# A change to a kernel

A Trainium2 kernel in raw Bass. Each change is traced through the code before it is run; then its result is given, and at the end why.

## The inputs

From the reference program:

~~~python
kernel_name = 'mk_adaln_ffn_d2_seqx_r4_b8ac17'
~~~

The reference program's inputs, by name, type and shape:

~~~text
x: float32 [32, 64, 512]
itok_B_1_198: int32 [32]
itok_B_0_7: int32 [32]
fside_8xS_0: float32 [8, 64]
L0_cond_weights: float32 [200, 64, 64]
L0_ffn_W_r: float32 [8, 512]
L0_ffn_b_r: float32 [8]
L0_ffn_W1: float32 [2048, 512]
L0_ffn_b1: float32 [2048]
L0_ffn_W2: float32 [512, 2048]
L0_ffn_b2: float32 [512]
L0_ffn_A1: float32 [8, 8, 512]
L0_ffn_B1: float32 [8, 2048, 8]
L0_ffn_A2: float32 [8, 8, 2048]
L0_ffn_B2: float32 [8, 512, 8]
L1_cond_weights: float32 [8, 64, 64]
L1_ffn_gate_w: float32 [512, 8]
L1_ffn_w_gate: float32 [8, 512, 352]
L1_ffn_w_up: float32 [8, 512, 352]
L1_ffn_w_down: float32 [8, 352, 512]
L1_ffn_sw_gate: float32 [512, 704]
L1_ffn_sw_up: float32 [512, 704]
L1_ffn_sw_down: float32 [704, 512]
~~~

## The kernel

This version passes the check below. Parts that the changes do not touch are left out, as marked.

~~~python
from contextlib import ExitStack
import concourse.bass as bass
from concourse import mybir
F32 = mybir.dt.float32
F32R = mybir.dt.float32r
BF16 = mybir.dt.bfloat16
I32 = mybir.dt.int32
ALU = mybir.AluOpType
ACT = mybir.ActivationFunctionType
AX = mybir.AxisListType
P = 128
D = 512
DC = D // P
SEQ = 64
E = 8
SUP = 512
TPS = SUP // P
LORA_SCALE = 2.0
def adaln_ffn(nc, x, itok0, itok1, side, cond0, router0, router0_b, w1b, b1, b2, b2s,
              cond1, gate1, wgu1, wdn1, sgu1, sdn1, out):
    N = x.shape[0]
    J = N // P
    NS = N // SUP
    FT = w1b.shape[0]
    ER = router0.shape[1] - E
    assert ER % E == 0
    STEPS = NS * FT
    H1 = wdn1.shape[1]
    HC = -(-H1 // P)
    HP = sdn1.shape[0]
    SH = -(-HP // P)
# ... lines 32 to 43 left out
    scr = lambda name, shape, dt=F32: nc.dram_tensor(name, shape, dt, kind="Internal").ap()
# ... lines 45 to 49 left out
    x1_d = scr("x1_d", (N, D))
    with ExitStack() as top:
        def sem(name):
            return top.enter_context(nc.semaphore(name))
        def tensors(stack):
            return lambda name, shape, dt=F32: stack.enter_context(nc.sbuf_tensor(name, shape, dt))
        psum = lambda name, shape, dt=F32: top.enter_context(nc.psum_tensor(name, shape, dt))
        ps_h = psum("ps_h", [P, 2, SUP])
        ps_y = psum("ps_y", [P, TPS, D])
        ps_u = psum("ps_u", [P, 2, SUP])
        sb = tensors(top)
        ident = sb("ident", [P, P])
        zero16 = sb("zero16", [P, SUP], BF16)
# ... lines 63 to 67 left out
        cw1 = sb("cw1", [P, J, SEQ])
        side_col = sb("side_col", [P, J])
        bdq = [sb(f"bdq{u}", [P, TPS, P]) for u in range(2)]
        it_row = [sb(f"it_row{k}", [1, 2 * J], I32) for k in range(2)]
        l0 = ExitStack()
# ... lines 73 to 81 stand in the diff
                             for u in range(2)])
        w_raw = [sb(f"w_raw{u}", [P, WROW]) for u in range(2)]
        w_hl = [sb(f"w_hl{u}", [P, 2 * WT], F32R) for u in range(2)]
# ... lines 85 to 87 left out
        bias1 = sb("bias1", [P, FT])
# ... lines 89 to 98 left out
        sb = tensors(prep)
# ... lines 100 to 114 left out
        sb = tensors(mainp)
# ... lines 116 to 121 left out
        xres = sb("xres", [P, TPS, D])
# ... lines 123 to 133 left out
        sb = tensors(l1)
        acc = sb("acc", [P, J, D])
        gate_raw = sb("gate_raw", [P, DC, E])
        gate_hl = sb("gate_hl", [P, DC, 2, E], F32R)
        lg1 = sb("lg1", [P, J, 2, E])
        q1 = {n: sb(f"q1_{n}", [P, J, E]) for n in ("l", "p", "q", "oh0", "oh1")}
        c1 = {n: sb(f"c1_{n}", [P, J]) for n in ("m", "s")}
# ... lines 141 to 160 left out
        w1k_hi = sb("w1k_hi", [P, 2, J], F32R)
        w1k_lo = sb("w1k_lo", [P, 2, J])
        slot_tok = sb("slot_tok", [P, ETAB], I32)
# ... lines 164 to 169 stand in the diff
        oh = tensors(slots)
        oh_lane = oh("oh_lane", [P, J, P], F32R)
        oh_vals = oh("oh_vals", [P, J, 3, ETAB], F32R)
# ... lines 173 to 177 left out
        xc = sb("xc", [P, TPS, D])
        xs_hi = [sb(f"xs_hi{u}", [P, DC, SUP], F32R) for u in range(2)]
        xs_lo = [sb(f"xs_lo{u}", [P, DC, SUP], F32R) for u in range(2)]
# ... lines 181 to 190 left out
        sb = tensors(routed)
# ... lines 192 to 224 left out
        z_ok = sem("z_ok")
# ... lines 226 to 249 left out
        x1_st = sem("x1_st")
        a_done = sem("a_done")
        z_done = sem("z_done")
# ... lines 253 to 257 left out
        d_done = sem("d_done")
        z2_ok = sem("z2_ok")
        y_done = sem("y_done")
        y_read = sem("y_read")
        y_moved = sem("y_moved")
        x_summed = sem("x_summed")
        ech = sem("ech")
        xb_done = sem("xb_done")
        l0_over = sem("l0_over")
        cw1_in = [sem(f"cw1_in{h}") for h in range(2)]
        gate_in = sem("gate_in")
        gate_done = sem("gate_done")
        acc_in = [sem(f"acc_in{s}") for s in range(NS)]
        bdq_zero = sem("bdq_zero")
        bdq_done = sem("bdq_done")
        c1_done = sem("c1_done")
        xc_done = sem("xc_done")
        xc_st = sem("xc_st")
        xt1_done = sem("xt1_done")
        xs_hi_done = sem("xs_hi_done")
        xs_lo_done = sem("xs_lo_done")
        lg1_done = sem("lg1_done")
        lgt1_cp = sem("lgt1_cp")
        lgt1_done = sem("lgt1_done")
        lg1_read = sem("lg1_read")
# ... lines 283 to 295 left out
        s_in = [sem(f"s_in{u}") for u in range(2)]
        s_hi_done = sem("s_hi_done")
        sg_lo_done = [sem(f"sg_lo_done{u}") for u in range(2)]
        sd_lo_done = sem("sd_lo_done")
# ... lines 300 to 328 left out
        def opened(eng, *sems, by=1):
            for which in sems:
                eng.sem_inc(which, by)
        def leave(eng, which):
            eng.drain().then_inc(which, 1)
        def through(eng, which, count):
            leave(eng, which)
            eng.wait_ge(which, count)
# ... lines 337 to 342 stand in the diff
            k = q if s == 0 else q + TPS
# ... lines 344 to 349 stand in the diff
            kept = (w2_hi, w2_lo)[n - 2]
            return kept[:, KEEP:KEEP + DC, :], kept[:, KEEP + DC:FT, :]
        def half_of(k):
            return slice(k * J // 2, (k + 1) * J // 2)
        def mask_bank(s, k):
            return ps_y[:, 2 * s + k, :] if s < 2 else ps_u[:, k, :]
        def u1_bank(n):
            return ps_h[:, n % 2, :] if n < NS - 1 else ps_u[:, 1, :]
        def rho_bank(k):
            return ps_u[0:J // 2, 1, 0:P] if k else ps_y[0:J // 2, TPS - 1, 0:P]
# ... lines 360 to 363 left out
        def shared_halves(n):
            raw = s_raw[n % 2]
            if n < DC:
                return sg_hi[:, n], sg_lo[:, n], raw[:]
            q = 2 * (n - DC)
            return tuple(t[:, q:q + 2, :].rearrange("p q n -> p (q n)") for t in (sd_hi, sd_lo)) + (raw[:, 0:2 * D],)
        def load_block(eng, n, j, h, landed):
            at = (n * TPS + j) * 2 + h
            b = eng.value_load(it_row[0][0:1, at:at + 1], min_val=0, max_val=cond0.shape[0] // SEQ - 1)
            eng.dma_start(bd[h * SEQ:(h + 1) * SEQ, n * TPS + j, h * SEQ:(h + 1) * SEQ],
                          cond0[bass.ds(b * SEQ, SEQ), :]).then_inc(landed, 16)
# ... lines 375 to 384 left out
        def _(sp):
# ... lines 386 to 427 left out
            def load_w1s(i):
                u = i % 2
                if i < FT + 2:
                    sp.wait_ge(w1_st[u], 16 * (FT // 2))
                sp.wait_ge(d_done, i)
                sp.wait_ge(h1_done, i + 1)
                sp.dma_start(w_hl[u][:].bitcast(F32), w1s_d[i % FT]).then_inc(w1s_in[u], 16)
            def load_acc(n):
                sp.dma_start(acc[:, n * TPS:(n + 1) * TPS, :],
# ... lines 437 to 448 stand in the diff
            load_w1(3)
            for n in range(2, NS):
# ... lines 451 to 455 left out
            for s in range(NS):
                for f in range(FT):
                    nxt = s * FT + f + 2
                    if 4 <= nxt < FT:
                        load_w1(nxt)
                    if s == 0 and f >= 2:
# ... lines 462 to 467 stand in the diff
                        sp.wait_ge(wrow_st, 32)
                    if s and f == 1:
# ... lines 470 to 474 left out
                    if f == XRES_AT:
                        sp.wait_ge(x1_st, 16 + 16 * s)
                    if XRES_AT <= f < XRES_AT + TPS:
                        load_xres(s, f - XRES_AT)
                    if s and s + 1 < NS:
                        if f == XT_AT:
                            sp.wait_ge(g_done, 2 + s * FT)
                            load_weights(s + 1)
                            sp.wait_ge(xt_st[(s + 1) % 2], 32)
                        if XT_AT <= f < XT_AT + 2 * DC:
# ... lines 485 to 493 stand in the diff
            zero32 = zero16[:].bitcast(F32)
            for dst in (xc_d, out):
                for h in range(2):
# ... lines 497 to 503 stand in the diff
                sp.dma_start(xc_d[s * SUP:(s + 1) * SUP, :].rearrange("(j p) n -> p j n", p=P), xc[:])\
                    .then_inc(xc_st, 16)
# ... lines 506 to 515 left out
            sp.wait_ge(sd_lo_done, SH // 2)
            sp.wait_ge(xt1_done, DC * NS)
            sp.wait_ge(xc_st, 16 * NS)
            sp.wait_ge(xs_lo_done, DC * NS)
            sp.wait_ge(oh_mm, 2)
            load_expert(0)
            def store_acc(s):
                sp.wait_ge(sy_read, (s + 1) * TPS)
                sp.dma_start(out[s * SUP:(s + 1) * SUP, :].rearrange("(j p) n -> p j n", p=P),
                             acc[:, s * TPS:(s + 1) * TPS, :]).then_inc(out_st, 16)
# ... lines 526 to 533 left out
        def _(pool):
# ... lines 535 to 557 left out
            def low_w1(i, u):
# ... lines 559 to 561 left out
                nc.gpsimd.tensor_tensor(w_hl[u][:, WT + ER:2 * WT], w_raw[u][:, 0:WT - ER],
                                        w_hl[u][:, 0:WT - ER].bitcast(F32), ALU.subtract).then_inc(w1_lo_done, 1)
# ... lines 564 to 568 left out
            pool.wait_ge(g_done, 2 + (NS - 1) * FT)
            def load_s(n):
                u = n % 2
                if n < DC:
                    for k in range(2):
                        pool.dma_start(s_raw[u][:, k * HP:(k + 1) * HP],
                                       sgu1[n * P:(n + 1) * P, k * HP:(k + 1) * HP]).then_inc(s_in[u], 16)
                else:
                    q = 2 * (n - DC)
                    pool.dma_start(s_raw[u][:, 0:D], sdn1[q * P:(q + 1) * P, :]).then_inc(s_in[u], 16)
                    if q + 1 < FULL:
                        pool.dma_start(s_raw[u][:, D:2 * D], sdn1[(q + 1) * P:(q + 2) * P, :]).then_inc(s_in[u], 16)
                    else:
                        for k in range(2):
                            pool.dma_start(s_raw[u][k * HALF:(k + 1) * HALF, D:2 * D], sdn1[FULL * P:HP, :])\
# ... lines 584 to 614 stand in the diff
                    last = nc.gpsimd.tensor_tensor(oh_vals[:, :, n, :], oh_tile[:],
                                                   val[:, k, :].unsqueeze(2).to_broadcast([P, J, ETAB]), ALU.mult)
                last.then_inc(oh_vals_ok, 1)
# ... lines 618 to 625 left out
            def scatter_add(t):
# ... lines 627 to 631 left out
                pool.indirect_dma_start(out=out, in_=yt[t % 4][:], in_offset=None,
                                        out_offset=bass.IndirectOffsetOnAxis(ap=slot_tok[:, t:t + 1], axis=0),
                                        compute_op=ALU.add).then_inc(y_st, 16)
# ... lines 635 to 674 left out
        def _(act):
# ... lines 676 to 705 left out
            def logits_and_u1(n):
                act.wait_ge(u1_done, n + 1)
                act.wait_ge(lgt_done, n)
                rows = u1_bank(n)
# ... lines 710 to 716 left out
            def masks(s):
                for k, m in enumerate((m_base, m_step)):
                    act.wait_ge(mt_done, 2 * s + k + 1)
                    nc.scalar.copy(m[:, s * SUP:(s + 1) * SUP], mask_bank(s, k)).then_inc(mt_read, 1)
            def rho_rows(k):
                act.wait_ge(w01t_done, k + 1)
                nc.scalar.copy(rho_t[k][:], rho_bank(k)).then_inc(wt_sb, 1)
# ... lines 724 to 735 left out
            nc.scalar.activation(h0[0][:], zero16[:], ACT.Gelu_apprx_tanh).then_inc(warm, 1)
# ... lines 737 to 739 left out
            masks(0)
            act.wait_ge(wrow_st, 16)
# ... lines 742 to 747 stand in the diff
                nc.scalar.activation(h0[u][:], ps_h[:, u, :], ACT.Gelu_apprx_tanh, bias=bias1[:, f:f + 1])\
                    .then_inc(h0_done, 1)
            def gelu_second(i, f, u):
                act.wait_ge(z_done, i + 3)
                act.wait_ge(g1_done, i + 1)
                nc.scalar.activation(h1[u][:], ps_h[:, u, :], ACT.Gelu_apprx_tanh, bias=bias1[:, f:f + 1])\
# ... lines 754 to 775 left out
            def move_sums(s):
                for j, t in enumerate(zf):
                    jj = s * TPS + j
                    act.wait_ge(y_done, 1 + jj + 1)
                    nc.scalar.activation(t[:], ps_y[:, j, :], ACT.Copy, scale=w01[:, 0, jj:jj + 1])\
                        .then_inc(y_moved, 1)
            for s in range(1, NS):
                for f in range(FT):
                    if s == 1 and f == 1:
                        rho_rows(1)
# ... lines 786 to 816 stand in the diff
                    i = s * SH + q
                    if i:
                        act.wait_ge(mul_done, i)
                    act.wait_ge(gu_done, i + 1)
                    if shared_tile(q) < FULL:
                        nc.scalar.activation(sh_s[:], ps_h[:, q % 2, :], ACT.Silu).then_inc(sil_done, 1)
                    else:
                        for k in range(2):
                            nc.scalar.activation(sh_s[k * HALF:(k + 1) * HALF, :], ps_h[0:HALF, q % 2, :], ACT.Silu)
                        nc.scalar.copy(sh_u[:], ps_h[HALF:P, q % 2, :]).then_inc(sil_done, 1)
# ... lines 827 to 836 left out
            def x_high(t, first=False):
                act.wait_ge(xgt_done, t + 1)
                nc.scalar.copy(xg_hi[:].rearrange("p c n -> p (c n)"), ps_u[:, 0, :]).then_inc(xg_hi_done, 1)
                if not first:
                    act.wait_ge(xg_lo_done, t)
                nc.scalar.copy(xg_f[:], ps_u[:, 0, :]).then_inc(xg_f_done, 1)
# ... lines 843 to 885 left out
        def _(dve):
# ... lines 887 to 968 left out
            def place_z(n):
                s, k = n // 2, n % 2
                z, cols = (z_base, z_step)[k][:, s % 2, :], slice(s * SUP, (s + 1) * SUP)
                dve.wait_ge(mt_read, n + 1)
                dve.wait_ge(u1_read, s + 1)
                link(tt(zf[k][:], u1t[:, cols], (m_base, m_step)[k][:, cols], ALU.mult))
                link(nc.vector.tensor_copy(z, zf[k][:]))
                tt(z[ER:P], zf[k][ER:P, :], z[ER:P].bitcast(F32), ALU.subtract).then_inc(z_ok, 1)
# ... lines 977 to 999 left out
            def hidden_tile(i, v, u, sums=None):
                n = i * G_OPS
                dve.wait_ge(h1_done, i + 3)
                tt(h1[u][:], h1[u][:], wb[:, v, :], ALU.mult).then_inc(gch, 1)
                dve.wait_ge(h0_done, i + 1)
                dve.wait_ge(gch, n + 1)
                tt(h0[u][:], h0[u][:], h1[u][:], ALU.add).then_inc(gch, 1)
                dve.wait_ge(d_done, i + 1)
                dve.wait_ge(gch, n + 2)
                nc.vector.tensor_copy(g_hi[u][:], h0[u][:]).then_inc(gch, 1)
                dve.wait_ge(gch, n + 3)
                tt(g_lo[u][:], h0[u][:], g_hi[u][:].bitcast(F32), ALU.subtract).then_inc(g_done, 1)
                if sums is not None:
                    add_sums(sums, range(TPS // 2, TPS))
                nc.vector.tensor_copy(g1_hi[u][:], h1[u][:]).then_inc(gch, 1)
                dve.wait_ge(gch, n + 4)
                tt(g1_lo[u][:], h1[u][:], g1_hi[u][:].bitcast(F32), ALU.subtract).then_inc(g1_done, 1)
            def bias_rows(s):
                dve.wait_ge(xres_in, (s + 1) * 16 * TPS)
                for j in range(TPS):
                    jj = s * TPS + j
                    last = nc.vector.scalar_tensor_tensor(out=xres[:, j, :], in0=b2_rows[:], scalar=wsum[:, jj:jj + 1],
                                                          in1=xres[:, j, :], op0=ALU.mult, op1=ALU.add)
                last.then_inc(xb_done, 1)
            def low_rank(s):
                dve.wait_ge(d_done, 2 + (s + 1) * FT)
                cols = slice(s * SUP, (s + 1) * SUP)
                tt(zz[:], ps_u[:, 0, :], m_base[:, cols], ALU.mult).then_inc(ech, 1)
                tt(zq[:], ps_u[:, 1, :], m_step[:, cols], ALU.mult).then_inc(ech, 1)
                dve.wait_ge(ech, s * 4 + 2)
                tt(zz[:], zz[:], zq[:], ALU.add).then_inc(ech, 1)
                dve.wait_ge(ech, s * 4 + 3)
                dve.wait_ge(y_done, 1 + s * TPS)
                nc.vector.tensor_copy(z2_hi[:], zz[:]).then_inc(ech, 1)
                dve.wait_ge(ech, s * 4 + 4)
                tt(z2_lo[:], zz[:], z2_hi[:].bitcast(F32), ALU.subtract).then_inc(z2_ok, 1)
            def add_moved(s):
                for j, t in enumerate(zf):
                    dve.wait_ge(y_moved, s * 2 + j + 1)
                    tt(xres[:, j, :], t[:], xres[:, j, :], ALU.add).then_inc(x_summed, 1)
            def add_sums(s, js):
                dve.wait_ge(xb_done, s + 1)
                for j in js:
                    jj = s * TPS + j
# ... lines 1044 to 1049 stand in the diff
                if s == 0:
                    for f in range(FT):
                        hidden_tile(f, v, f % 2)
# ... lines 1053 to 1055 left out
                        if f + 2 < FT:
# ... lines 1057 to 1064 left out
                        if f in (5, 9):
                            place_z(2 + f // 9)
                else:
                    if s + 1 < NS:
                        spread_masks(s + 1, [m[:] for m in mexp_next])
# ... lines 1070 to 1120 stand in the diff
                    below_max(q1, c1, lg1[:], None, r1_max)
                    shares(q1, c1, r1_exp)
                choose(q1, c1, k, w1k[:, k, :])
                if k == 1:
                    tt(mask16[:], q1["oh0"][:], q1["oh1"][:], ALU.add).then_inc(mask_ok, 1)
            def count_tokens():
                nc.vector.tensor_scalar(tok_f[:], tok_id[:], float(N), None, ALU.subtract)
                dve.wait_ge(cnt_done, 1)
                tot = ps_u[:, 0, P:2 * P].rearrange("p (j e) -> p j e", e=E)
                link(nc.vector.tensor_copy(rank[:], ps_u[:, 0, 0:P].rearrange("p (j e) -> p j e", e=E)))
# ... lines 1131 to 1196 left out
            def slot_lists():
# ... lines 1198 to 1200 left out
                tt(slot_w[:], ps_u[:, 1, 2 * ETAB:3 * ETAB], slot_w[:], ALU.add).then_inc(slot_ok, 1)
            def split_expert(e, u, k):
# ... lines 1203 to 1206 left out
                if k == 0:
                    for c in range(DC):
                        last = nc.vector.tensor_copy(eg_hi[:, u, c], raw_g[:, c])
                    last.then_inc(e_ch, 1)
                elif k == 1:
                    dve.wait_ge(e_ch, 2 * e + 1)
                    for c in range(DC):
                        tt(eg_lo[:, u, c], raw_g[:, c], eg_hi[:, u, c].bitcast(F32), ALU.subtract)
                elif k == 2:
# ... lines 1216 to 1218 left out
                else:
                    dve.wait_ge(e_ch, 2 * e + 2)
                    for c in range(full):
# ... lines 1222 to 1240 stand in the diff
                    dve.wait_ge(sil_done, i + 1)
                    if i:
                        dve.wait_ge(slo_done, i)
                    if o < FULL:
                        tt(sh_g[:], sh_s[:], ps_y[:, q % 2, :], ALU.mult).then_inc(mul_done, 1)
                    else:
# ... lines 1247 to 1252 stand in the diff
                    dve.wait_ge(shi_done, i + 1)
                    if o < FULL:
                        tt(sh_lo[:, o, :], sh_g[:], sh_hi[:, o, :].bitcast(F32), ALU.subtract).then_inc(slo_done, 1)
                    else:
                        tt(sh_hi[HALF:P, o, :], sh_g[HALF:P, :], sh_hi[HALF:P, o, :].bitcast(F32), ALU.subtract)\
                            .then_inc(slo_done, 1)
                    if rows_step_after_gate_up(s, q):
                        rows_step(*rows_step_after_gate_up(s, q))
# ... lines 1261 to 1270 left out
                for j in range(TPS):
                    dve.wait_ge(sy_done, s * TPS + j + 1)
                    a = acc[:, s * TPS + j, :]
                    tt(a, ps_y[:, 2 + j % 2, :], a, ALU.add).then_inc(sy_read, 1)
# ... lines 1275 to 1291 left out
        def _(pe):
            mm = nc.tensor.matmul
            def logit_rows(n):
                pe.wait_ge(lgt_cp, n + 1)
                pe.wait_ge(lu_done, n)
                for j in range(TPS):
                    at = lgt_at(n, j)
                    last = nc.tensor.transpose(ps_u[:, 0, at:at + 2 * E], lg_t[:, j * P:(j + 1) * P],
                                               ident[0:2 * E, 0:2 * E])
                last.then_inc(lgt_done, 1)
            def keep_warm(bank, count):
                for _ in range(count):
                    mm(bank, zero16[:, 0:P], zero16[:], start=True, stop=True)
# ... lines 1305 to 1309 left out
            def cond_x(n, between=None):
# ... lines 1311 to 1316 left out
                for c in range(DC):
# ... lines 1318 to 1320 left out
                    for j in range(TPS):
                        last = mm(ps_y[:, c, j * P:(j + 1) * P], x_in[u][:, j, c * P:(c + 1) * P],
                                  bd[:, n * TPS + j, :], start=True, stop=True)
                    last.then_inc(cond_done, 1)
            def router_and_u1(n, between=lambda: None):
# ... lines 1326 to 1332 left out
                for c in range(DC):
# ... lines 1334 to 1337 left out
                    last = mm(o[0:ER], u1_lo[:, c, :], hi[:, c, :], start=False, stop=(c == DC - 1),
# ... lines 1339 to 1343 left out
            def masks(s):
# ... lines 1345 to 1348 left out
                for k in range(2):
                    pe.wait_ge(mexp_ok, 2 * s + k + 1)
                    expanded = mexp_first[k][:, s * TPS:(s + 1) * TPS] if s < 2 else mexp_next[k][:]
                    for j in range(TPS):
                        last = mm(mask_bank(s, k)[:, j * P:(j + 1) * P], expanded[:, j], ident16[:],
# ... lines 1354 to 1384 left out
            def down(i, f, u, half, s=0):
# ... lines 1386 to 1392 left out
                for j in range(half * 2, half * 2 + 2):
                    cols = slice(j * P, (j + 1) * P)
                    if first and s:
                        which = (y_moved, y_read)[half]
# ... lines 1397 to 1407 left out
                hi, lo = ((g_hi, g_lo), (g1_hi, g1_lo))[half]
# ... lines 1409 to 1414 left out
                last = mm(ps_u[:, half, :], a2, lo[u][:], start=False, **kw)
                if half == 1:
                    last.then_inc(d_done, 1)
# ... lines 1418 to 1422 left out
            def sums_end(s):
                pe.wait_ge(z2_ok, s + 1)
                for j in range(TPS):
                    cols = slice(j * P, (j + 1) * P)
                    mm(ps_y[:, j, :], z2_hi[:, cols], b2s_hi[:], start=False, stop=False, skip_group_check=True)
# ... lines 1428 to 1433 stand in the diff
                if s:
                    hidden_x(base + 1, v, 1, rows)
                    hidden_z(s, 1)
                    second(base, s, 0)
                    sums_end(s - 1)
# ... lines 1439 to 1447 left out
                with pe.Fori(1, FT // 2) as m:
                    for u in range(2):
                        step(m * 2 + (base + u), s, v, m * 2 + u, u, m + rows if s else None)
                if s + 1 < NS:
                    if s + 1 >= 2:
                        pe.wait_ge(xt_in[1 - v], 16 * 2 * DC)
                    hidden(base + FT, s + 1, 1 - v, 0, rows + FT // 2)
# ... lines 1455 to 1461 stand in the diff
            cond_x(1)
            router_and_u1(0)
# ... lines 1464 to 1480 left out
                second(0, 0, 0)
                second(1, 0, 1)
# ... lines 1483 to 1491 stand in the diff
                    pe.wait_ge(acc_in[s], 16)
                    pe.wait_ge(bdq_done, 2 * (s + 1))
                    if k == 0 and s:
                        pe.wait_ge(lg1_read, s)
                    for j in (2 * k, 2 * k + 1):
                        if j >= 2:
                            pe.wait_ge(xc_done, s * TPS + j - 1)
                        mm(ps_u[:, j % 2, :], bdq[u][:, j, :], acc[:, s * TPS + j, :], start=True, stop=True)\
                            .then_inc(c1_done, 1)
# ... lines 1501 to 1510 stand in the diff
                    pe.wait_ge(gate_done, 2)
                    pe.wait_ge(xs_lo_done, (s + 1) * DC)
                    for c in range(DC):
                        w = gate_hl[:, c].rearrange("p k e -> p (k e)")
                        mm(ps_u[0:2 * E, 0, :], w, xs_hi[u][:, c, :], start=(c == 0), stop=False)
                        last = mm(ps_u[0:2 * E, 0, :], w, xs_lo[u][:, c, :], start=False, stop=(c == DC - 1))
                    last.then_inc(lg1_done, 1)
                else:
                    pe.wait_ge(lgt1_cp, s + 1)
                    for j in range(TPS):
                        last = nc.tensor.transpose(ps_u[:, 1, j * 2 * E:(j + 1) * 2 * E], lgt1[:, j * P:(j + 1) * P],
                                                   ident[0:2 * E, 0:2 * E])
# ... lines 1523 to 1533 stand in the diff
                        if i == 0 and k == 0:
                            pe.wait_ge(sg_lo_done[c % 2], c // 2 + 1)
                        mm(o, sg_hi[:, c, cols], xs_hi[u][:, c, :], start=(c == 0), stop=False)
                        mm(o, sg_hi[:, c, cols], xs_lo[u][:, c, :], start=False, stop=False)
                        last = mm(o, sg_lo[:, c, cols], xs_hi[u][:, c, :], start=False, stop=(c == DC - 1))
                last.then_inc(gu_done, 1)
            def down_shared(s, j):
                if s == 0 and j == 0:
                    pe.wait_ge(sd_lo_done, SH // 2)
# ... lines 1543 to 1546 left out
                for q in range(SH):
                    if j == 0:
                        pe.wait_ge(slo_done, s * SH + q + 1)
                    t = shared_tile(q)
                    mm(o, sh_hi[:, t, cols], sd_hi[:, t, :], start=(q == 0), stop=False)
                    last = mm(o, sh_hi[:, t, cols], sd_lo[:, t, :], start=False, stop=False)
                    if t < FULL:
                        last = mm(o, sh_lo[:, t, cols], sd_hi[:, t, :], start=False, stop=(q == SH - 1))
                last.then_inc(sy_done, 1)
            def slot_sums(k):
                pe.wait_ge(oh_lane_ok, k + 1)
                pe.wait_ge(oh_vals_ok, k + 1)
                for j in range(J):
# ... lines 1560 to 1571 stand in the diff
                        pe.wait_ge(mask_ok, 1)
                        mask_row = mask16[:].rearrange("p j e -> p (j e)")
                        mm(ps_u[:, 0, 0:P], tri[:], mask_row, start=True, stop=True)
                        mm(ps_u[:, 0, P:2 * P], ones16[:], mask_row, start=True, stop=True).then_inc(cnt_done, 1)
# ... lines 1576 to 1587 left out
            def turn_x(t, u, n, first=False):
# ... lines 1589 to 1591 left out
                for c in range(DC):
                    last = nc.tensor.transpose(ps_u[:, 0, c * P:(c + 1) * P], xg[u][:, c * P:(c + 1) * P], ident[:])
                last.then_inc(xgt_done, 1)
            def gate_or_up(t, u, eb, k):
# ... lines 1596 to 1608 left out
                for c in range(DC):
                    last = mm(o, xg_lo[:, c, :], w(eg_hi, c), start=False, stop=(c == DC - 1))
                last.then_inc((rgate_done, rup_done)[k], 1)
            def turn_g(t):
# ... lines 1613 to 1615 left out
                for c in range(HC):
                    last = nc.tensor.transpose(ps_u[:, 1, c * P:(c + 1) * P], rg[:, c * P:(c + 1) * P], ident[:])
                last.then_inc(rgt_done, 1)
            def down_routed(t, u, eb):
# ... lines 1620 to 1630 left out
                for c in range(HC):
                    k = min(P, H1 - c * P)
                    last = mm(o, rgt_lo[0:k, c, :], w(ed_hi, c, k), start=False, stop=(c == HC - 1))
# ... lines 1634 to 1689 left out
        gate1=c(g["L1_ffn_gate_w"]),
# ... lines 1691 to 1708 left out
~~~

## The check

Each version is built for the chip and then run in the instruction-level simulator with its race detector on. The run must end, and the outputs must be finite and agree with the reference within bounds. A version can fail by a data race, a semaphore race, a deadlock, NaN or inf, wrong values, a read of memory that it has not written, or a refusal by the build. The simulator fills memory that was never written with NaN and refuses most reads of bytes that still belong to an earlier tile. The race detector takes semaphore waits and drains, with what follows from them, as order. Queue order serves between TensorE's matmuls and transposes, except in the row-tile case below; on another engine it does not order a compute instruction's write after an earlier compute instruction's read, whatever the distance. It also counts as data races, when nothing orders them, two engines on one PSUM bank and 32-partition quadrant, reads included; two matmuls from different row tiles of one tiling mode into one bank and quadrant; and two Pool instructions in which different Q7 cores both read or both write the same 16 partitions, the cores being counted from each operand's start partition. A wait on an engine's compute instruction covers its earlier compute instructions. Most reads of SBUF or PSUM bytes last written under another tensor's name are refused, padding included.

## Change 1, to the kernel above

~~~diff
--- before.py
+++ after.py
@@ -73,9 +73,9 @@
         sb = tensors(l0)
         w2_hi = sb("w2_hi", [P, FT, D], F32R)
         w2_lo = sb("w2_lo", [P, FT, D], F32R)
+        u1t = sb("u1t", [P, N])
         z_base = sb("z_base", [P, 2, SUP], F32R)
         z_step = sb("z_step", [P, 2, SUP], F32R)
-        u1t = sb("u1t", [P, N])
         m_base = sb("m_base", [P, N], BF16)
         m_step = sb("m_step", [P, N], BF16)
         xt_hi, xt_lo = zip(*[[sb(f"xt_{half}{u}", [P, DC, SUP], F32R) for half in ("hi", "lo")]
@@ -164,6 +164,7 @@
         slot_w = sb("slot_w", [P, ETAB])
         shared = ExitStack()
         sb = tensors(shared)
+        sb("kept_for_w2", [P, 72])
         sg_hi = sb("sg_hi", [P, DC, 2 * HP], F32R)
         sg_lo = sb("sg_lo", [P, DC, 2 * HP], F32R)
         slots = ExitStack()
@@ -337,6 +338,7 @@
         block = top.enter_context(nc.Block())
         G_OPS = 4
         XRES_AT, XT_AT = 3, 7
+        X1_STORED = 16 + 16 * (NS - 1) + 16 * TPS
         ROWS_STEPS = 6
         ROUTE_AT = ROWS_STEPS - TPS - 1
         def rows_step_after_gate_up(s, q):
@@ -344,6 +346,8 @@
             return (s + 1, k) if s + 1 < NS and k < ROWS_STEPS else None
         def rows_step_after_down(s, j):
             return (s + 2, j) if s + 2 < NS else None
+        def turn_bank(s, c):
+            return ps_h[:, c % 2, :] if s == 0 and c >= 2 else ps_u[:, c % 2, :]
         def xt_of(n):
             if n < 2:
                 return xt_hi[n], xt_lo[n]
@@ -437,12 +441,14 @@
                              x1_d[n * SUP:(n + 1) * SUP, :].rearrange("(j p) n -> p j n", p=P)).then_inc(acc_in[n], 16)
             def store_x1(s):
                 if s == NS - 1:
-                    sp.wait_ge(y_read, s * TPS // 2 + TPS)
+                    for j in range(TPS):
+                        sp.wait_ge(y_read, s * TPS // 2 + j + 1)
+                        sp.dma_start(x1_d[s * SUP + j * P:s * SUP + (j + 1) * P, :], xres[:, j, :]).then_inc(x1_st, 16)
                 else:
                     sp.wait_ge(y_read, (s + 1) * TPS // 2)
                     sp.wait_ge(x_summed, (s + 1) * TPS // 2)
-                sp.dma_start(x1_d[s * SUP:(s + 1) * SUP, :].rearrange("(j p) n -> p j n", p=P), xres[:])\
-                    .then_inc(x1_st, 16)
+                    sp.dma_start(x1_d[s * SUP:(s + 1) * SUP, :].rearrange("(j p) n -> p j n", p=P), xres[:])\
+                        .then_inc(x1_st, 16)
             for f in range(2):
                 store_w1(f)
             load_w1(2)
@@ -462,6 +468,11 @@
                         store_w1(f)
                     if FT <= nxt <= STEPS:
                         load_w1s(nxt)
+                    if s == NS - 1 and f in (TPS, 2 * TPS):
+                        sp.wait_ge(d_done, 2 + s * FT + f)
+                        load_acc(f // TPS - 1)
+                        if f == TPS:
+                            sp.dma_start(gate_raw[:], gate1.rearrange("(c p) n -> p c n", p=P)).then_inc(gate_in, 16)
                     if s == 1 and f == 2:
                         sp.wait_ge(wt_sb, 2)
                         sp.dma_start(wrow_d[J // 2:J, :], rho_t[1][:]).then_inc(wrow_st, 16)
@@ -485,9 +496,6 @@
                             load_xt(s + 1, f - XT_AT)
             sp.wait_ge(d_done, 2 + STEPS)
             sp.wait_ge(x1_st, 16 + 16 * (NS - 1))
-            for n in range(2):
-                load_acc(n)
-            sp.dma_start(gate_raw[:], gate1.rearrange("(c p) n -> p c n", p=P)).then_inc(gate_in, 16)
             leave(sp, l0_over)
             store_x1(NS - 1)
             sp.wait_ge(l0_over, 5)
@@ -497,7 +505,7 @@
                     sp.dma_start(dst[N:N + P, h * (D // 2):(h + 1) * (D // 2)], zero32).then_inc(zero_st, 16)
             for s in range(NS):
                 if s == 1:
-                    sp.wait_ge(x1_st, 16 + 16 * NS)
+                    sp.wait_ge(x1_st, X1_STORED)
                 if s in (1, 2):
                     load_acc(s + 1)
                 sp.wait_ge(xc_done, (s + 1) * TPS)
@@ -584,31 +592,35 @@
                                 .then_inc(s_in[u], 16)
             load_s(0)
             load_s(1)
-            through(pool, l0_over, 5)
+            leave(pool, l0_over)
+            def low_s(n, which):
+                pool.wait_ge(s_hi_done, n + 1)
+                hi, lo, raw = shared_halves(n)
+                nc.gpsimd.tensor_tensor(lo, raw, hi.bitcast(F32), ALU.subtract).then_inc(which, 1)
+            for n in range(DC):
+                if n == 0:
+                    pool.wait_ge(z_ok, 2 * NS)
+                elif n == 1:
+                    pool.wait_ge(a_done, STEPS)
+                elif n == 2:
+                    pool.wait_ge(z_done, 2 + STEPS)
+                else:
+                    pool.wait_ge(ech, 4 * (NS - 1) + 2)
+                low_s(n, sg_lo_done[n % 2])
+                pool.wait_ge(sg_lo_done[n % 2], n // 2 + 1)
+                load_s(n + 2)
+            pool.wait_ge(l0_over, 5)
             nc.gpsimd.iota(lane[:], pattern=[[1, P]], base=0, channel_multiplier=0,
                            allow_small_or_imprecise_dtypes=True).then_inc(slot_set, 1)
             nc.gpsimd.iota(pad_row[:], pattern=[[1, 1]], base=N, channel_multiplier=1,
                            allow_small_or_imprecise_dtypes=True).then_inc(slot_set, 1)
             nc.gpsimd.iota(etile[:], pattern=[[1, ETAB]], base=0, channel_multiplier=0,
                            allow_small_or_imprecise_dtypes=True).then_inc(slot_set, 1)
-            for n in range(2, DC + SH // 2):
-                if n - 2 < DC and n % 2 == 0:
-                    pool.wait_ge(sg_lo_done[0], n // 2)
-                elif n - 2 < DC:
-                    pool.wait_ge(s_hi_done, n - 1)
-                    hi, lo, raw = shared_halves(n - 2)
-                    nc.gpsimd.tensor_tensor(lo, raw, hi.bitcast(F32), ALU.subtract).then_inc(sg_lo_done[1], 1)
-                    pool.wait_ge(sg_lo_done[1], n // 2)
-                else:
-                    pool.wait_ge(s_hi_done, n - 1)
-                    hi, lo, raw = shared_halves(n - 2)
-                    nc.gpsimd.tensor_tensor(lo, raw, hi.bitcast(F32), ALU.subtract).then_inc(sd_lo_done, 1)
-                    pool.wait_ge(sd_lo_done, n - 1 - DC)
-                load_s(n)
-            for n in range(DC + SH // 2 - 2, DC + SH // 2):
-                pool.wait_ge(s_hi_done, n + 1)
-                hi, lo, raw = shared_halves(n)
-                nc.gpsimd.tensor_tensor(lo, raw, hi.bitcast(F32), ALU.subtract).then_inc(sd_lo_done, 1)
+            for n in range(DC, DC + SH // 2):
+                low_s(n, sd_lo_done)
+                if n + 2 < DC + SH // 2:
+                    pool.wait_ge(sd_lo_done, n - DC + 1)
+                    load_s(n + 2)
             def slot_values(k):
                 pool.wait_ge(oh_tile_ok, k + 1)
                 for n, val in enumerate((carry[:], w1k_hi[:].bitcast(F32), w1k_lo[:])):
@@ -742,6 +754,13 @@
             act.dma_start(wb[:, 0, :], wrow_d[0:TPS, :].rearrange("(o j) p -> o (j p)", o=1).partition_broadcast(P))\
                 .then_inc(wb_in[0], 16)
             act.wait_ge(warm, 1)
+            def high_s(n):
+                u = n % 2
+                act.wait_ge(s_in[u], 32 * (n // 2 + 1) + (16 if n == DC + SH // 2 - 1 else 0))
+                if n < DC:
+                    act.wait_ge(d_done, 2 + (NS - 1) * FT + (8, 11, 14, 16)[n])
+                hi, lo, raw = shared_halves(n)
+                nc.scalar.copy(hi, raw).then_inc(s_hi_done, 1)
             def gelu_first(i, f, u):
                 act.wait_ge(a_done, i + 1)
                 act.wait_ge(g_done, i + 1)
@@ -786,31 +805,33 @@
                     gelus(s * FT + f, f, f % 2, s - 1 if f == 1 else None)
                     if s + 1 < NS and f == 1:
                         masks(s + 1)
-            through(act, l0_over, 5)
-            def high_s(n):
-                u = n % 2
-                act.wait_ge(s_in[u], 32 * (n // 2 + 1) + (16 if n == DC + SH // 2 - 1 else 0))
-                hi, lo, raw = shared_halves(n)
-                nc.scalar.copy(hi, raw).then_inc(s_hi_done, 1)
+                    if s == NS - 1 and f in (FT - 4, FT - 2, FT - 1):
+                        high_s((FT - 4, FT - 2, FT - 1).index(f))
+            def take_x(j):
+                act.wait_ge(c1_done, j + 1)
+                nc.scalar.activation(xc[:, j, :], ps_h[:, j % 2, :], ACT.Identity, bias=side_col[:, j:j + 1])\
+                    .then_inc(xc_done, 1)
+            nc.scalar.activation(c1["m"][:], zero16[:, 0:J], ACT.Silu)
+            for h in range(2):
+                act.wait_ge(cw1_in[h], 16 * 2 * J)
+            take_x(2)
+            take_x(3)
+            high_s(3)
             def rows_step(s, k):
                 if k in (2, 3):
                     for c in (2 * k - 4, 2 * k - 3):
                         act.wait_ge(xt1_done, s * DC + c + 1)
                         if s >= 2:
                             act.wait_ge(gu_done, (s - 1) * SH)
-                        nc.scalar.copy(xs_hi[s % 2][:, c, :], ps_u[:, c % 2, :]).then_inc(xs_hi_done, 1)
+                        nc.scalar.copy(xs_hi[s % 2][:, c, :], turn_bank(s, c)).then_inc(xs_hi_done, 1)
                 if k == 4:
                     act.wait_ge(lg1_done, s + 1)
                     if s:
                         act.wait_ge(lgt1_done, s)
                     nc.scalar.copy(lgt1[:], ps_u[0:2 * E, 0, :]).then_inc(lgt1_cp, 1)
-            high_s(0)
-            high_s(1)
-            nc.scalar.activation(c1["m"][:], zero16[:, 0:J], ACT.Silu)
             rows_step(0, 2)
             rows_step(0, 3)
-            high_s(2)
-            high_s(3)
+            through(act, l0_over, 5)
             rows_step(0, 4)
             for s in range(NS):
                 for q in range(SH):
@@ -1044,6 +1065,46 @@
                     dve.wait_ge(y_done, 1 + jj + 1)
                     nc.vector.scalar_tensor_tensor(out=xres[:, j, :], in0=ps_y[:, j, :], scalar=w01[:, 0, jj:jj + 1],
                                                    in1=xres[:, j, :], op0=ALU.mult, op1=ALU.add).then_inc(y_read, 1)
+            def diagonals(s):
+                if s < 2:
+                    for h in range(2):
+                        dve.wait_ge(cw1_in[h], 16 * 2 * J)
+                    dve.wait_ge(bdq_zero, 2)
+                u = s % 2
+                for h in range(2):
+                    rows = slice(h * SEQ, (h + 1) * SEQ)
+                    nc.vector.tensor_copy(bdq[u][rows, :, h * SEQ:(h + 1) * SEQ],
+                                          cw1[rows, s * TPS:(s + 1) * TPS, :]).then_inc(bdq_done, 1)
+            def split_gate():
+                dve.wait_ge(gate_in, 16)
+                nc.vector.tensor_copy(gate_hl[:, :, 0, :], gate_raw[:]).then_inc(gate_done, 1)
+                dve.wait_ge(gate_done, 1)
+                tt(gate_hl[:, :, 1, :], gate_raw[:], gate_hl[:, :, 0, :].bitcast(F32), ALU.subtract)\
+                    .then_inc(gate_done, 1)
+            def take_x(j):
+                dve.wait_ge(c1_done, j + 1)
+                nc.vector.tensor_scalar(xc[:, j, :], ps_h[:, j % 2, :], side_col[:, j:j + 1], None, ALU.add)\
+                    .then_inc(xc_done, 1)
+            def rows_step(s, k):
+                if k < 2:
+                    for j in (2 * k, 2 * k + 1):
+                        dve.wait_ge(xc_st, 16 * s)
+                        dve.wait_ge(xt1_done, DC * s)
+                        dve.wait_ge(c1_done, s * TPS + j + 1)
+                        jj = s * TPS + j
+                        nc.vector.tensor_scalar(xc[:, j, :], ps_u[:, j % 2, :], side_col[:, jj:jj + 1], None, ALU.add)\
+                            .then_inc(xc_done, 1)
+                    if k == 1 and s + 1 < NS:
+                        diagonals(s + 1)
+                elif k < 4:
+                    for c in (2 * k - 4, 2 * k - 3):
+                        dve.wait_ge(xs_hi_done, s * DC + c + 1)
+                        tt(xs_lo[s % 2][:, c, :], turn_bank(s, c), xs_hi[s % 2][:, c, :].bitcast(F32),
+                           ALU.subtract).then_inc(xs_lo_done, 1)
+                elif k == 5:
+                    dve.wait_ge(lgt1_done, s + 1)
+                    nc.vector.tensor_copy(lg1[:, s * TPS:(s + 1) * TPS].rearrange("p j k e -> p (j k e)"),
+                                          ps_u[:, 1, 0:TPS * 2 * E]).then_inc(lg1_read, 1)
             for s in range(NS):
                 v = s % 2
                 dve.wait_ge(wb_in[v], (s // 2 + 1) * 16)
@@ -1070,51 +1131,30 @@
                     hidden_tile(s * FT, v, 0, sums=s - 1)
                     add_moved(s - 1)
                     hidden_tile(s * FT + 1, v, 1)
-                    turns = ((1, 3), (3, 5), (5, FT // 2)) if s + 1 < NS else ((1, FT // 2),)
+                    turns = ((1, 3), (3, 5), (5, FT // 2 - (s + 1 == NS)))
                     for k, (a, b) in enumerate(turns):
                         with dve.Fori(a, b) as m:
                             for u in range(2):
                                 hidden_tile(m * 2 + (s * FT + u), v, u)
                         if k < len(turns) - 1:
-                            place_z(2 * (s + 1) + k)
-                bias_rows(s)
+                            if s + 1 < NS:
+                                place_z(2 * (s + 1) + k)
+                            else:
+                                diagonals(k)
+                    if s + 1 == NS:
+                        split_gate()
+                        bias_rows(s)
+                        for u in range(2):
+                            hidden_tile(s * FT + FT - 2 + u, v, u)
+                        take_x(0)
+                        take_x(1)
+                if s + 1 < NS:
+                    bias_rows(s)
                 low_rank(s)
-            def diagonals(s):
-                u = s % 2
-                for h in range(2):
-                    rows = slice(h * SEQ, (h + 1) * SEQ)
-                    nc.vector.tensor_copy(bdq[u][rows, :, h * SEQ:(h + 1) * SEQ],
-                                          cw1[rows, s * TPS:(s + 1) * TPS, :]).then_inc(bdq_done, 1)
-            for h in range(2):
-                dve.wait_ge(cw1_in[h], 16 * 2 * J)
-            dve.wait_ge(bdq_zero, 2)
-            diagonals(0)
+            for k in (2, 3):
+                rows_step(0, k)
             through(dve, l0_over, 5)
-            def low_s(n):
-                dve.wait_ge(s_hi_done, n + 1)
-                hi, lo, raw = shared_halves(n)
-                tt(lo, raw, hi.bitcast(F32), ALU.subtract).then_inc(sg_lo_done[0], 1)
-            def rows_step(s, k):
-                if k < 2:
-                    for j in (2 * k, 2 * k + 1):
-                        if s:
-                            dve.wait_ge(xc_st, 16 * s)
-                            dve.wait_ge(xt1_done, DC * s)
-                        dve.wait_ge(c1_done, s * TPS + j + 1)
-                        jj = s * TPS + j
-                        nc.vector.tensor_scalar(xc[:, j, :], ps_u[:, j % 2, :], side_col[:, jj:jj + 1], None, ALU.add)\
-                            .then_inc(xc_done, 1)
-                    if k == 1 and s + 1 < NS:
-                        diagonals(s + 1)
-                elif k < 4:
-                    for c in (2 * k - 4, 2 * k - 3):
-                        dve.wait_ge(xs_hi_done, s * DC + c + 1)
-                        tt(xs_lo[s % 2][:, c, :], ps_u[:, c % 2, :], xs_hi[s % 2][:, c, :].bitcast(F32),
-                           ALU.subtract).then_inc(xs_lo_done, 1)
-                elif k == 5:
-                    dve.wait_ge(lgt1_done, s + 1)
-                    nc.vector.tensor_copy(lg1[:, s * TPS:(s + 1) * TPS].rearrange("p j k e -> p (j k e)"),
-                                          ps_u[:, 1, 0:TPS * 2 * E]).then_inc(lg1_read, 1)
+            add_sums(NS - 1, range(TPS))
             def route_tokens(k):
                 if k == 0:
                     dve.wait_ge(lg1_read, NS)
@@ -1222,19 +1262,6 @@
                         tt(ed_lo[:, u, c], raw_d[:, c], ed_hi[:, u, c].bitcast(F32), ALU.subtract)
                     tt(ed_lo[0:tail, u, full], raw_t, ed_hi[0:tail, u, full].bitcast(F32), ALU.subtract)\
                         .then_inc(e_done, 1)
-            rows_step(0, 0)
-            low_s(0)
-            rows_step(0, 1)
-            dve.wait_ge(gate_in, 16)
-            nc.vector.tensor_copy(gate_hl[:, :, 0, :], gate_raw[:]).then_inc(gate_done, 1)
-            dve.wait_ge(gate_done, 1)
-            tt(gate_hl[:, :, 1, :], gate_raw[:], gate_hl[:, :, 0, :].bitcast(F32), ALU.subtract).then_inc(gate_done, 1)
-            rows_step(0, 2)
-            rows_step(0, 3)
-            low_s(2)
-            add_sums(NS - 1, range(TPS))
-            rows_step(0, 5)
-            dve.wait_ge(x1_st, 16 + 16 * NS)
             for s in range(NS):
                 for q in range(SH):
                     i, o = s * SH + q, shared_tile(q)
@@ -1247,6 +1274,9 @@
                         tt(sh_g[0:HALF, :], sh_s[0:HALF, :], sh_u[:], ALU.mult)
                         tt(sh_g[HALF:P, :], sh_s[HALF:P, :], ps_h[HALF:P, q % 2, :], ALU.mult).then_inc(mul_done, 1)
                     dve.wait_ge(mul_done, i + 1)
+                    if i == 0:
+                        rows_step(0, 5)
+                        dve.wait_ge(x1_st, X1_STORED)
                     if s:
                         dve.wait_ge(sy_done, s * TPS)
                     nc.vector.tensor_copy(sh_hi[:, o, :], sh_g[:]).then_inc(shi_done, 1)
@@ -1428,6 +1458,13 @@
                     mm(ps_y[:, j, :], z2_hi[:, cols], b2s_lo[:], start=False, stop=False, skip_group_check=True)
                     mm(ps_y[:, j, :], z2_lo[:, cols], b2s_hi[:], start=False, stop=True, skip_group_check=True)\
                         .then_inc(y_done, 1)
+            def cond_rows(j):
+                if j == 0:
+                    pe.wait_ge(acc_in[0], 16)
+                    pe.wait_ge(bdq_done, 2)
+                if j == 2:
+                    pe.wait_ge(xc_done, 2)
+                mm(ps_h[:, j % 2, :], bdq[0][:, j, :], acc[:, j, :], start=True, stop=True).then_inc(c1_done, 1)
             def super_tile(s, v):
                 base = s * FT
                 rows = (s - 1) * (FT // 2) + 1
@@ -1455,7 +1492,9 @@
                 else:
                     pe.wait_ge(w1s_in[0], 16 * (rows + FT // 2))
                     pe.wait_ge(h1_done, base + FT + 2)
-                    keep_warm(ps_h[:, 0, :], 8)
+                    keep_warm(ps_h[:, 0, :], 4)
+                    cond_rows(0)
+                    cond_rows(1)
                 down(base + FT - 1, FT - 1, 1, 0, s)
                 down(base + FT - 1, FT - 1, 1, 1, s)
             cond_x(0)
@@ -1483,9 +1522,6 @@
             router_and_u1(3, between=seconds)
             for s in range(NS):
                 super_tile(s, s % 2)
-            keep_warm(ps_h[:, 0, :], 12)
-            sums_end(NS - 1)
-            through(pe, l0_over, 5)
             def rows_step(s, k):
                 u = s % 2
                 if k < 2:
@@ -1501,10 +1537,12 @@
                 elif k < 4:
                     pe.wait_ge(xc_done, (s + 1) * TPS)
                     for c in (2 * k - 4, 2 * k - 3):
-                        if c >= 2:
+                        if s == 0 and c == 0:
+                            pe.wait_ge(ech, 4 * (NS - 1) + 2)
+                        if s and c >= 2:
                             pe.wait_ge(xs_lo_done, s * DC + c - 1)
                         for j in range(TPS):
-                            last = nc.tensor.transpose(ps_u[:, c % 2, j * P:(j + 1) * P],
+                            last = nc.tensor.transpose(turn_bank(s, c)[:, j * P:(j + 1) * P],
                                                        xc[:, j, c * P:(c + 1) * P], ident[:])
                         last.then_inc(xt1_done, 1)
                 elif k == 4:
@@ -1523,11 +1561,11 @@
                     last.then_inc(lgt1_done, 1)
             def gate_up_shared(s, q):
                 u, i, t = s % 2, s * SH + q, shared_tile(q)
-                if i == 0:
-                    pe.wait_ge(y_read, (NS - 1) * TPS // 2 + TPS)
                 if i >= 2:
                     pe.wait_ge(mul_done, i - 1)
                 for k, o in ((0, ps_h[:, q % 2, :]), (1, ps_y[:, q % 2, :]))[0:2 if t < FULL else 1]:
+                    if i == 1 and k == 1:
+                        pe.wait_ge(y_read, (NS - 1) * TPS // 2 + TPS)
                     at = (k * FULL + t) * P if t < FULL else 2 * FULL * P
                     cols = slice(at, at + P)
                     for c in range(DC):
@@ -1560,12 +1598,18 @@
                     last = mm(ps_u[:, 1, 0:3 * ETAB], oh_lane[:, j, :], oh_vals[:, j].rearrange("p k t -> p (k t)"),
                               start=(k == 0 and j == 0), stop=(k == 1 and j == J - 1))
                 last.then_inc(oh_mm, 1)
-            for k in range(ROWS_STEPS):
-                rows_step(0, k)
-                keep_warm(ps_h[:, 0, :], 2)
+            cond_rows(2)
+            cond_rows(3)
+            rows_step(0, 2)
+            rows_step(0, 3)
+            sums_end(NS - 1)
+            through(pe, l0_over, 5)
+            rows_step(0, 4)
             for s in range(NS):
                 for q in range(SH):
                     gate_up_shared(s, q)
+                    if (s, q) == (0, 0):
+                        rows_step(0, 5)
                     if rows_step_after_gate_up(s, q):
                         rows_step(*rows_step_after_gate_up(s, q))
                     if (s, q) == (NS - 2, ROUTE_AT + 2):
~~~

### Trace

1. Hunks in order.
 - `u1t` moves ahead of `z_base`; a 72-word pad `kept_for_w2` goes before `sg_hi`.
 - `X1_STORED` and `turn_bank` are new.
 - `store_x1(NS-1)` becomes four DMAs on `x1_st`.
 - SP loads `acc` 0, 1 and `gate_raw` inside the last super tile.
 - Pool: `low_s` for all n, `iota` later.
 - ACT: `high_s` 0..2 in the last super tile, `take_x(2)`, `take_x(3)`, `high_s(3)`, then row steps 2 and 3 before `l0_over`.
 - DVE: `diagonals`, `split_gate`, `bias_rows` and `take_x` move earlier; `rows_step(0, 5)` and the `x1_st` wait move inside i == 0.
 - PE: `cond_rows` on `ps_h`, transposes on `turn_bank`, and the `y_read` wait moves to i == 1, k == 1.

2. Sizes. `router_and_u1(3...)` fits NS = 4, so N = 2048 and J = 16; the tuple (8, 11, 14, 16) fits FT = 16. ROWS_STEPS = 6 fits SH = 6, HP = 704. Bytes from the l0 base: `w2_hi` 0..32768, `w2_lo` ..65536, `u1t` ..73728, `z_base` ..77824, `z_step` ..81920, `m_base` ..86016, `m_step` ..90112.

3. Early `acc`. If `acc` starts at the same base, `load_acc(0)` covers 0..8192, tiles 0..3 of `w2_hi`. It waits `d_done` 2+48+4; `low_rank` waits 2+(s+1)*FT, so the count is 2 plus finished tiles, and tiles 0..3 are done. `load_acc(1)` covers tiles 4..7 and waits for 8. `gate_raw` sits at 32768 in `w2_lo` tile 0, also finished. The DRAM source is covered by `sp.wait_ge(x1_st, 16 + 16 * s)` at f == 3, which is 64.

4. Does `high_s` overwrite live `w2_lo`? A chunk is 2*704*4 = 5632 bytes. The full start offset cannot be summed, since lines 141-160 are left out, but sg_hi ending at 65536 would start it at 43008. Chunks then end at 48640, 54272, 59904 and 65536, needing tiles below 8, 11, 14 and 16. The four constants equal these exactly.

5. Does `low_s` overwrite l0 data? With `sg_lo` at 65536, chunk 0 lies in `u1t`; `z_ok` 8 follows the last `place_z` read. Chunk 1 ends at 76800 in `z_base`; it waits `a_done` 64. Chunk 2 ends at 82432, through `z_step` and s = 0 columns of `m_base`; it waits `z_done` 66, and `z_ok` already covers `low_rank(0)`. Chunk 3 ends at 88064 in both masks; `ech` 14 is both last multiplications. The `u1t` move is what makes these waits match.

6. Counts on Pool. `load_s(2..5)` follow `low_s(0..3)` and the matching `sg_lo_done`; n = 4 loads 6 after `sd_lo_done` 1. `s_in[0]` for n = 6 reaches 3*32+48 = 144, as `high_s` asks. `sd_lo_done` ends at 3 = SH // 2. `sg_lo_done[0]` and `[1]` end at 2, matching the c // 2 + 1 wait.

7. Can ACT and Pool lock? `high_s(2)` needs `load_s(2)`, hence `low_s(0)`, hence `z_ok` 8 and `s_hi_done` 1, both earlier. `high_s(3)` needs `low_s(1)` and `a_done` 64, given by PE before the last gelu. Its `d_done` 66 precedes `cond_rows(2)` on PE. No cycle.

8. Conditioning. PE waits `h1_done` 66, so ACT has left `ps_h`. `cond_rows(0)` and `(1)` fill banks 0 and 1. DVE reads them on `c1_done` 1 and 2; `cond_rows(2)` waits `xc_done` 2 and so also protects row 3. ACT reads on 3 and 4. The two engines' increments of `xc_done` are ordered by that same wait. Both readers have waited `cw1_in` at 512; 32 DMAs per half for 16 blocks suggests side rows are included, though the loader is left out.

9. `diagonals`. The last turns are (1,3), (3,5), (5,7): diagonals 0 and 1 come between, and tiles 14 and 15 follow explicitly. DVE `rows_step(0, 1)` is gone, and diagonal 2 comes in `rows_step(1, 1)` after `c1_done` 8, past all PE reads of `bdq[0]`.

10. Transposes. c = 0, 1 use `ps_u` after `ech` 14, so `low_rank` has read both banks. c = 2, 3 use `ps_h` after `xc_done` 4. DVE reads each bank only after ACT's `xs_hi_done`. `rows_step(0, 4)` waits `xs_lo_done` 4, which frees `ps_u` and `ps_h` for it and for `gate_up_shared(0, 0)`. Those bank and quadrant pairs are therefore apart in time, as the Trainium skill's PSUM page requires even for two reads.

11. Does `gate_up_shared(0, 0)` write `ps_y[:, 0, :]` while `add_sums` reads it? The `y_read` wait exists only at i == 1. The slice `[0:2 if t < FULL else 1]` skips k = 1 for the half tile. `shared_tile` is left out, but `down_shared` sets stop only on the `sh_lo` matmul of q == SH-1, so the half tile is not last and the order is permuted. The wait at i == 1 fits the half tile at q = 0. At i == 1 `y_read` 10 covers all four sums. It closes only if `shared_tile(0) == FULL`.

12. `l0_over`. SP leaves after `d_done` 66; Pool leaves at once; ACT and DVE after row step 3; PE after `sums_end(3)`, whose `z2_ok` 4 DVE gives before its row steps. SP then waits `y_read` 7..10 from DVE, which needs only the five leaves. No cycle.

13. `x1_st` totals 16+48+64 = X1_STORED, and the late waits ask for the full total. Store j waits `y_read` 6+j+1, matching DVE's order.

14. Now `sh_g` is written before the `x1_st` wait. Does it lie on `xres`? Its allocation is left out. `sh_s` was already written by ACT without that wait in the passing version, and the wait still precedes `sh_hi`. No printed line shows an overlap. The early writes of `xc` and `xs_*` before `l0_over` have the same limit.

15. DVE at i == 0: `rows_step(0, 5)` waits `lgt1_done`; PE transposes straight after `gate_up_shared(0, 0)`, and ACT's `lgt1` copy precedes its Silu. PE's `rows_step(1, 0)` then waits `lg1_read` 1, which DVE gives. No lock.

16. Weighing: no printed line gives a certain fault. The riskiest access is the first gate/up write beside `add_sums` on `ps_y`, closed by the half-tile slice with the `y_read` wait at i == 1, k == 1. The remaining doubt is a race through unseen addresses of `xc`, `xs_*` or `sh_g`. The forecast is that the version passes.

Verdict before the run: it passes the check (chance of passing: 75 in 100).

### Result

The version passed the check. It also gave the right result on a Trainium2 chip.

## Why change 1 passed

A near version failed with a semaphore race:

~~~text
SemaphoreRace: Activation (I-2378) increments semaphore 182:xc_done from 2 to 3 and is not ordered after PE (I-5791)'s wait for it >= 2, which can be met by DVE (I-3994) (incremented it to 2) and also by this update: on hardware the wait may pass after either.
~~~

From that version to this one:

~~~diff
--- before.py
+++ after.py
@@ -1463,6 +1463,6 @@
                     pe.wait_ge(acc_in[0], 16)
                     pe.wait_ge(bdq_done, 2)
-                if j >= 2:
-                    pe.wait_ge(xc_done, j - 1)
+                if j == 2:
+                    pe.wait_ge(xc_done, 2)
                 mm(ps_h[:, j % 2, :], bdq[0][:, j, :], acc[:, j, :], start=True, stop=True).then_inc(c1_done, 1)
             def super_tile(s, v):
~~~

The fragile place is the handover of `ps_h[:, j % 2, :]` between two readers that share one counter. DVE's `take_x(0)` and `take_x(1)` and ACT's `take_x(2)` and `take_x(3)` all increment `xc_done`. PE must not write row 2 into bank 0 or row 3 into bank 1 before DVE has read rows 0 and 1.

The line that keeps this right is `pe.wait_ge(xc_done, 2)` under `if j == 2`. ACT's first increment needs `c1_done` 3, which only `cond_rows(2)` gives, and that comes after the wait. A count of 2 can then only mean DVE's two reads, and both banks are free.

The near version waited `j - 1`: 1 before row 2, then 2 before row 3. Row 2's matmul could release ACT before DVE finished row 1. The message names this: Activation's increment of `xc_done` is "not ordered after PE (I-5791)'s wait for it >= 2", which DVE (I-3994) can also meet. By the code, `xc_done` could reach 2 from DVE's row 0 and ACT's row 2, so row 3 could overwrite bank 1 while DVE read it.

The rule behind the message: an increment that a wait does not count, but that could meet it in place of one that it counts, must be ordered after that wait or after the increments that it counts.

The trace in hindsight. The forecast was right. Step 8 decided it: `cond_rows(2)` waits `xc_done` 2, which protects row 3 and also orders the two engines' increments.

Steps 3 to 5 rested on assumed start addresses of `acc` and `sg_hi`, step 11 on the unprinted `shared_tile`, and step 14 on unseen places of `xc`, `xs_*` and `sh_g`. The pass settles that the checker finds no unordered overlap there. The chip run gave the right result but by itself does not prove the order.

To carry over. When a change splits the readers of alternating PSUM banks between two engines that increment one semaphore, check that each wait's count can be reached only by the intended increments. Look whether the work issued after an earlier wait releases the other engine's increment too soon.
